# A change to a kernel

A Trainium2 kernel in raw Bass. Each change is traced through the code before it is run; then its result is given, and at the end why.

## The inputs

From the reference program:

~~~python
kernel_name = 'mk_seq_preln_d1_jaxref_r8_92be91'
_drawn_inputs = setup_inputs
def setup_inputs(seed: int=0):
    np.random.seed(seed)
    _w = jnp.asarray
    def _L0_attn_setup():
        import jax, jax.numpy as jnp
        import numpy as np
        B, L, D = (2, 256, 256)
        H, HK = (32, 8)
        HD = D // H
        W = 128
        key = jax.random.key(seed)
        ks = jax.random.split(key, 5)
        s = 1.0 / np.sqrt(D).astype(np.float32)
        return {'x': jax.random.normal(ks[0], (B, L, D), jnp.float32), 'wq': jax.random.normal(ks[1], (D, D), jnp.float32) * s, 'wk': jax.random.normal(ks[2], (D, HK * HD), jnp.float32) * s, 'wv': jax.random.normal(ks[3], (D, HK * HD), jnp.float32) * s, 'wo': jax.random.normal(ks[4], (D, D), jnp.float32) * s}
    _L0_attn_in = _L0_attn_setup()
    def _L0_ffn_setup():
        import jax, jax.numpy as jnp
        import numpy as np
        E, TOPK, H, I, NSH = (8, 2, 256, 640, 2)
        B, S = (2, 128)
        key = jax.random.key(seed)
        ks = jax.random.split(key, 8)
        sc = 0.02
        return {'x': jax.random.normal(ks[0], (B, S, H), dtype=jnp.float32), 'w_router': jax.random.normal(ks[1], (E, H), dtype=jnp.float32), 'wg': jax.random.normal(ks[2], (E, I, H), dtype=jnp.float32) * sc, 'wu': jax.random.normal(ks[3], (E, I, H), dtype=jnp.float32) * sc, 'wd': jax.random.normal(ks[4], (E, H, I), dtype=jnp.float32) * sc, 'sg': jax.random.normal(ks[5], (NSH, I, H), dtype=jnp.float32) * sc, 'su': jax.random.normal(ks[6], (NSH, I, H), dtype=jnp.float32) * sc, 'sd': jax.random.normal(ks[7], (NSH, H, I), dtype=jnp.float32) * sc}
    _L0_ffn_in = _L0_ffn_setup()
    _d = {'L0_attn_x': _L0_attn_in['x'], 'L0_attn_wq': _L0_attn_in['wq'], 'L0_attn_wk': _L0_attn_in['wk'], 'L0_attn_wv': _L0_attn_in['wv'], 'L0_attn_wo': _L0_attn_in['wo'], 'L0_ffn_w_router': _L0_ffn_in['w_router'], 'L0_ffn_wg': _L0_ffn_in['wg'], 'L0_ffn_wu': _L0_ffn_in['wu'], 'L0_ffn_wd': _L0_ffn_in['wd'], 'L0_ffn_sg': _L0_ffn_in['sg'], 'L0_ffn_su': _L0_ffn_in['su'], 'L0_ffn_sd': _L0_ffn_in['sd']}
    _x0 = _d['L0_attn_x']
    _d['L0_attn_x'] = jax.random.normal(jax.random.fold_in(jax.random.key(seed), 1), (2, 1024, 256), dtype=_x0.dtype)
    del _x0
    return _d
def setup_inputs(seed=0):
    import zlib
    import numpy as np
    out = dict(_drawn_inputs(seed))
    spreads = {}
    factors = {'L0_ffn_w_router': 3.41, 'L0_ffn_wg': 2.991, 'L0_ffn_wu': 2.963, 'L0_ffn_wd': 2.961}
    for name, (base, spread) in spreads.items():
        noise = np.random.default_rng([zlib.crc32(name.encode()), seed]).standard_normal(out[name].shape)
        drawn = base * np.exp(spread * noise) if base else spread * noise
        out[name] = jnp.asarray(drawn.astype(out[name].dtype))
    for name, factor in factors.items():
        out[name] = (out[name] * factor).astype(out[name].dtype)
    return out
~~~

## The kernel

This version passes the check below. Parts that the changes do not touch are left out, as marked.

~~~python
from contextlib import ExitStack
import numpy as np
import concourse.bass as bass
from concourse import mybir
P = 128
B, L, D = 2, 1024, 256
T = B * L
NT = T // P
H, KV, HD = 32, 8, 8
REP = H // KV
BAND = 128
E, TOPK, I, NSH = 8, 2, 640, 2
KD = D // P
KI = I // P
NC = 4
CT = T // NC
TPC = CT // P
NG = B * KV
# ... lines 19 to 27 left out
NTILE = TOPK * T // P + E
NSLOT = NTILE * P
ALU = mybir.AluOpType
ACT = mybir.ActivationFunctionType
AX = mybir.AxisListType.X
F32 = mybir.dt.float32
BF16 = mybir.dt.bfloat16
I32 = mybir.dt.int32
U32 = mybir.dt.uint32
ds = bass.ds
QC, KT = L // 512, L // P
UNITS = QC * KT
# ... lines 40 to 43 left out
FIRST = 1
# ... lines 45 to 51 left out
    qc, kt = divmod(u, KT)
# ... lines 53 to 62 left out
def build(nc, x, wq, wk, wv, wo, wr, wexp, wsh, out):
    q_scr = nc.dram_tensor("q_scr", [PARTS, NG, HD, REP * L], BF16).ap()
# ... lines 65 to 72 stand in the diff
            return ctx.enter_context(nc.sbuf_tensor(name, shape, dt))[tuple(slice(None) for _ in shape)]
# ... lines 74 to 80 stand in the diff
        rstd = sb("rstd", [P, TPC])
        wo_sb = sb("wo_sb", [P, KD, D])
        wr_sb = sb("wr_sb", [P, KD, E])
        logits = sb("logits", [P, NT, E])
# ... lines 85 to 96 stand in the diff
        onesb = sb("onesb", [P, P], BF16)
        WEXP = KD * 2 * I + KI * D
        arena = sb("arena", [P, E * WEXP])
        top = [0]
        def carve(n):
            a = arena[:, top[0]:top[0] + n]
            top[0] += n
            assert top[0] <= E * WEXP, top[0]
            return a
        wshare = sb("wshare", [P, NSH, WEXP])
        prob = carve(RING * 512).rearrange("p (c q) -> p c q", c=RING)
        ring_end = top[0]
        top[0] = 0
        xn1 = carve(2 * TPC * D).rearrange("p (s t d) -> p s t d", s=2, d=D)
        x1T = carve(2 * KD * CT).rearrange("p (s k t) -> p s k t", s=2, k=KD)
# ... lines 112 to 127 stand in the diff
        wv_sb = carve(KD * KV * HD).rearrange("p (k n) -> p k n", k=KD)
        vaug = carve(NG * KT * 32).rearrange("p (g t c) -> p g t c", g=NG, t=KT)
# ... lines 130 to 137 stand in the diff
        norms = carve(NC)
        norm = carve(1)
        norm_row = carve(6)
        flag = carve(1).bitcast(I32)
        shift_by = carve(1)
# ... lines 143 to 149 stand in the diff
            n = int(np.prod(shape))
            a = wshare[:, :, :].rearrange("p j n -> p (j n)")[:, top_w[0]:top_w[0] + n]
            top_w[0] += n
            assert top_w[0] <= NSH * WEXP
            return a
        xsb = carve_w(2, D).rearrange("p (s d) -> p s d", s=2)
        xsT = carve_w(2, KD, P).rearrange("p (s k t) -> p s k t", s=2, k=KD)
        gact = carve_w(2, I).rearrange("p (s i) -> p s i", s=2)
# ... lines 158 to 172 stand in the diff
        s_ready, s_free, masked, p_free, acc_free = (sem(n) for n in ("s_ready", "s_free", "masked", "p_free", "acc_free"))
        v_staged = sem("v_staged")
# ... lines 175 to 190 stand in the diff
        a_sq, a_norm, u_norm, u_top, u_root, u_row, u_bias, u_flag = (sem(n) for n in (
            "a_sq", "a_norm", "u_norm", "u_top", "u_root", "u_row", "u_bias", "u_flag"))
# ... lines 193 to 199 stand in the diff
        QK_STORE = 16 * 3
        STACK_IN = 16 * 2 * PARTS
        PAIR_IN = STACK_IN + 16
        block = ctx.enter_context(nc.Block())
        def wait_apart(eng, what, value):
            eng.wait_ge(what, value)
            eng.sem_inc(apart, 1)
        def layernorm(eng, src, dst, base, n0, xn_done, round_):
            n = n0
            for t in range(TPC):
                nc.vector.bn_stats(stats[:, t, :], src(t)).then_inc(dve_step, 1)
                n += 1
            for t in range(TPC):
                wait_apart(eng, dve_step, base + n0 + t + 1)
                nc.vector.bn_aggr(meanvar[:, t, :], stats[:, t, :]).then_inc(dve_step, 1)
                n += 1
            eng.wait_ge(dve_step, base + n)
            nc.vector.tensor_scalar(rstd[:, :], meanvar[:, :, 1], EPS, None, ALU.add).then_inc(ln_var, 1)
# ... lines 218 to 220 left out
            eng.wait_ge(dve_step, base + n)
# ... lines 222 to 227 left out
            last.then_inc(xn_done, 1)
            return n
# ... lines 230 to 236 stand in the diff
                             x[b * L:(b + 1) * L, :].rearrange("(t p) d -> p t d", p=P)).then_inc(x_half[b], 16)
            for dst, w in ((wq_sb, wq), (wk_sb, wk), (wv_sb, wv), (wo_sb, wo), (wr_sb, wr)):
                sp.dma_start(dst, w.rearrange("(k p) n -> p k n", p=P)).then_inc(w_in, 16)
            for j in range(NSH):
                sp.dma_start(wshare[:, j, :], wsh[j]).then_inc(wsh_in, 16)
            sp.wait_ge(zero_ready, 1)
            for n in range(2):
# ... lines 244 to 252 stand in the diff
                    for m in range(3):
                        sp.wait_ge(a_p2, (b * QC + qc) * 3 + m + 1)
                        rows = (q_rows[:, ds(b * (H * HD) + m * P, P), qc * CT:(qc + 1) * CT] if m < 2 else
                                k_scr[:, ds(b * (KV * HD), KV * HD), qc * CT:(qc + 1) * CT])
                        r = P if m < 2 else KV * HD
                        sp.dma_start(rows.rearrange("a r t -> r a t"), parts[0:r, qc, m, :, :]).then_inc(qk_stored[qc], 16)
            for qc in range(QC):
                sp.wait_ge(qk_stored[qc], B * QK_STORE + FIRST)
            sp.wait_ge(shift_stored, 32 + FIRST)
            sp.wait_ge(const, N_CONST)
            def load_stack(n, s, sems):
                for r in range(PARTS):
                    sp.dma_start(qst[r * 24:(r + 1) * 24, s, :, :],
                                 q_scr[:, ds(n, 1)].rearrange("a o d x -> (o a) d x")).then_inc(sems, 16)
# ... lines 267 to 270 left out
            with sp.If(sp.value_load(flag[0:1, 0:1], min_val=0, max_val=1) > 0):
# ... lines 272 to 278 left out
                sp.wait_ge(m_scores, NG * REP * KT + FIRST)
            def load_pair(n, s):
                load_stack(n, s, st_in[s])
                sp.dma_start(qst[ROWS:ROWS + SHIFT_ROWS, s, :, :],
                             shift_scr[ds(n, 1)].rearrange("o a (h t) q -> (o a) h (t q)", h=REP)).then_inc(st_in[s], 16)
            def store_acc(n, qc):
                sp.wait_ge(acc_free, n * QC + (2 + qc + 1))
                for h in range(REP):
                    sp.dma_start(o_scr[qc, ds(n, 1), h, :, :].rearrange("o r t -> (o r) t"),
                                 osb[32 * h:32 * h + 2 * HD, qc, :]).then_inc(o_stored[qc], 16)
# ... lines 289 to 295 left out
                    store_acc(n, 1)
            load_pair(0, 0)
# ... lines 298 to 344 stand in the diff
            def step(ins):
                n[0] += 1
# ... lines 347 to 349 left out
            nc.gpsimd.affine_select(out=ident[:, :], in_=ident[:, :], compare_op=ALU.not_equal, fill=1.0, base=0,
                                    pattern=[[-1, P]], channel_multiplier=1).then_inc(first_const, 1)
            nc.gpsimd.memset(zero[:, :], 0.0).then_inc(zero_ready, 1)
            step(nc.gpsimd.memset(headsum[:, :, :], 1.0))
            for w, rows in enumerate((REP * HD, HD)):
                step(nc.gpsimd.affine_select(out=headsum[:, w, :], in_=headsum[:, w, :], compare_op=ALU.is_ge, fill=0.0,
                                             base=0, pattern=[[-rows, 32]], channel_multiplier=1))
                nc.gpsimd.affine_select(out=headsum[:, w, :], in_=headsum[:, w, :], compare_op=ALU.is_ge, fill=0.0,
                                        base=rows - 1, pattern=[[rows, 32]], channel_multiplier=-1) \
                    .then_inc(first_const, 1)
            step(nc.gpsimd.memset(vaug[:, :, :, :], 0.0))
            nc.gpsimd.memset(vaug[:, :, :, HD:2 * HD], 1.0).then_inc(first_const, 1)
            nc.gpsimd.memset(qst[:, :, :, :].bitcast(F32), 0.0).then_inc(const, 1)
            nc.gpsimd.memset(kst[:, :, :], 1.0).then_inc(const, 1)
            nc.gpsimd.memset(ones_row[:, :], 1.0).then_inc(const, 1)
            step(nc.gpsimd.memset(before[:, :], 1.0))
            nc.gpsimd.affine_select(out=before[:, :], in_=before[:, :], compare_op=ALU.is_gt, fill=0.0, base=0,
                                    pattern=[[1, P]], channel_multiplier=-1).then_inc(const, 1)
# ... lines 368 to 374 stand in the diff
            wide = (2 * KT - 1) * P
            step(nc.gpsimd.memset(bandmask[:, :], MASKED))
            step(nc.gpsimd.affine_select(out=bandmask[:, :], in_=bandmask[:, :], compare_op=ALU.is_gt, fill=0.0,
                                         base=(KT - 1) * P, pattern=[[-1, wide]], channel_multiplier=1))
            nc.gpsimd.affine_select(out=bandmask[:, :], in_=bandmask[:, :], compare_op=ALU.is_ge, fill=0.0,
                                    base=BAND - (KT - 1) * P, pattern=[[1, wide]], channel_multiplier=-1) \
                .then_inc(band_ready, 1)
            with pool.Fori(0, NG) as n_:
                for u in range(UNITS):
                    for qt, own in masked_tiles(u):
                        wait_apart(pool, s_free, n_ * NGR + (2 + last_group(u) + 1))
                        c0 = u * REP % RING
                        ap = prob[:, c0:c0 + REP, qt * P:(qt + 1) * P]
                        last = nc.gpsimd.affine_select(
# ... lines 389 to 415 stand in the diff
            def root(n):
                act.wait_ge(ln_var, n)
# ... lines 418 to 437 left out
            act.sem_inc(p_free, UNITS)
            with act.Fori(0, NG) as n:
                for k, (c, m) in enumerate(GROUPS):
                    back, u = freed_by(k)
                    act.wait_ge(p_free, n * UNITS + (UNITS * (1 - back) + u + 1))
# ... lines 443 to 445 left out
                        bias=shift_by[:, 0:1], scale=SCALE).then_inc(s_free, 1)
            def x2_out(c):
# ... lines 448 to 459 stand in the diff
                        x2_out(c + 1)
            root(NC + 1)
            x2_out(0)
            with act.Fori(0, NC - 1) as c:
# ... lines 464 to 469 stand in the diff
                nc.scalar.copy(xsT[:, p, :, :], ps[:, 7, 0:D].rearrange("p (k t) -> p k t", k=KD)).then_inc(e_xT, 1)
            def gate(j, p):
# ... lines 472 to 482 left out
            gate(NTILE - 1, 1)
        @block.vector
        def _(dve):
# ... lines 486 to 491 stand in the diff
            dve.wait_ge(first_const, N_FIRST)
            with dve.Fori(0, B) as b:
                for qc in range(QC):
# ... lines 495 to 497 left out
                for qc in range(QC):
                    c = b * QC + qc
                    dve.wait_ge(a_v, c + 1)
                    nc.vector.tensor_copy(vaug[:, ds(b * KV, KV), qc * TPC:(qc + 1) * TPC, 0:HD],
                                          ps[:, 5, 0:TPC * KV * HD].rearrange("p (t g d) -> p g t d", t=TPC, g=KV)) \
                        .then_inc(a_vsb, 1)
                    for m in range(3):
                        r = P if m < 2 else KV * HD
                        dve.wait_ge(a_p0, c * 3 + m + 1)
                        nc.vector.tensor_tensor(rem[0:r, qc, m, :], ps[0:r, 2 + m, :], parts[0:r, qc, m, 0, :],
                                                ALU.subtract).then_inc(a_rem, 1)
# ... lines 509 to 534 left out
            base = NC * A_DVE
# ... lines 536 to 557 left out
            def pair_out(g, s, more):
                for qc in range(QC):
                    dve.wait_ge(p_free, g * UNITS + (UNITS + (qc + 1) * KT))
                    dve.wait_ge(o_stored[qc], g * (16 * REP) + FIRST)
                    nc.vector.tensor_copy(osb[:, qc, :], ps[:, 6 + qc, :]).then_inc(acc_free, 1)
                if more:
                    stage_values(g + 2, s)
            stage_values(0, 0)
            stage_values(1, 1)
# ... lines 567 to 574 stand in the diff
            def normalize(c):
                dve.wait_ge(c_in, c * 64 + 64)
                nc.vector.reciprocal(denom, denom).then_inc(dve_step, 1)
                dve.wait_ge(dve_step, c * C_DVE + (first_base + 1))
                nc.vector.tensor_tensor(numer, numer, denom, ALU.mult).then_inc(c_oT, 1)
            def new_rows(c):
                n = 1
                for t in range(TPC):
                    dve.wait_ge(c_proj, c * 2 + (t // 2 + 1 + FIRST))
                    nc.vector.tensor_tensor(x_rows(c, t), x_rows(c, t), ps[:, 6 + t // 2, t % 2 * D:(t % 2 + 1) * D],
# ... lines 585 to 591 stand in the diff
            def xT_copy(c):
                dve.wait_ge(c_tp, c + 1)
                dve.wait_ge(c_xT, c * KD + KD)
                nc.vector.tensor_copy(xTc, ps[:, 6:8, :]).then_inc(c_xTc, 1)
            def logits_out(c):
                dve.wait_ge(c_lg, c + 1)
                nc.vector.tensor_scalar(logits[:, ds(c * TPC, TPC), :],
# ... lines 599 to 613 stand in the diff
                        xT_copy(c + 1)
                    if more and q == 6:
# ... lines 616 to 631 stand in the diff
                count[0] += 1
                ins.then_inc(dve_step, 1)
# ... lines 634 to 640 stand in the diff
                link(nc.vector.tensor_scalar(score, rt[:, 0], 1.0, None, ALU.add))
                link(nc.vector.reciprocal(score, score))
                def best(s, m, one):
# ... lines 644 to 652 left out
                nc.vector.tensor_copy(selb[:, :, :], sel).then_inc(r_sel, 1)
# ... lines 654 to 657 left out
            def place():
                dve.wait_ge(r_rank, 1)
# ... lines 660 to 663 left out
                for sh in (1, 2, 4, 8):
                    link(nc.vector.tensor_copy(scan[1 - a][:, 0:sh], scan[a][:, 0:sh]))
                    link(nc.vector.tensor_tensor(scan[1 - a][:, sh:NT], scan[a][:, sh:NT], scan[a][:, 0:NT - sh], ALU.add))
                    a = 1 - a
                link(nc.vector.tensor_tensor(pre, scan[a], total, ALU.subtract))
# ... lines 669 to 675 stand in the diff
                a = 0
                for sh in (1, 2, 4):
                    link(nc.vector.tensor_copy(ends[1 - a][:, 0:sh], ends[a][:, 0:sh]))
                    link(nc.vector.tensor_tensor(ends[1 - a][:, sh:E], ends[a][:, sh:E], ends[a][:, 0:E - sh], ALU.add))
                    a = 1 - a
                link(nc.vector.tensor_tensor(start, ends[a], ntile, ALU.subtract))
# ... lines 682 to 698 stand in the diff
                                        ps[:, 0:3, :].rearrange("p b n -> p (b n)")[:, I:2 * I], ALU.mult) \
                    .then_inc(e_hid, 1)
            def hT_out(j, p):
# ... lines 702 to 729 stand in the diff
            pe.wait_ge(w_in, 16 * 5)
            with pe.Fori(0, B) as b:
                for qc in range(QC):
# ... lines 733 to 739 left out
                    pe.wait_ge(a_xT, c * KD + KD)
# ... lines 741 to 826 left out
            def project(c):
                pe.wait_ge(c_oT, c + 1)
                pe.wait_ge(c_lsb, c + FIRST)
                for t in range(TPC):
# ... lines 831 to 834 left out
                    if t % 2:
                        last.then_inc(c_proj, 1)
            def transpose_rows(c):
                pe.wait_ge(c_xn, c + 1)
# ... lines 839 to 850 left out
            def ranks():
                pe.wait_ge(r_sel, 1)
# ... lines 853 to 858 stand in the diff
                for half in range(2):
                    for k in range(KD):
                        o = k * 2 * I + half * I + (q % KI) * P
# ... lines 862 to 875 stand in the diff
            def shared(c, more):
                for q in range(STEPS):
                    shared_up(c, q)
                    if more and q == 1:
                        project(c + 1)
# ... lines 881 to 893 stand in the diff
            pe.wait_ge(wsh_in, 16 * NSH)
            with pe.Fori(0, NC - 1) as c:
                shared(c, True)
# ... lines 897 to 904 stand in the diff
                pe.wait_ge(e_in[p], half * 16 + 16)
# ... lines 906 to 908 left out
                last.then_inc(e_tx, 1)
            PIECES = [(n0, min(512, 2 * I - n0)) for n0 in range(0, 2 * I, 512)]
            def routed_up(j, p, e, pieces, done):
                if not done:
                    pe.wait_ge(e_xT, j + 1 + FIRST)
                    pe.wait_ge(e_hid, j + FIRST)
# ... lines 915 to 957 left out
_OUT = ((B, L, D), "float32")
def kernel(**inputs):
# ... lines 960 to 976 left out
    }
# ... lines 978 to 984 stand in the diff
~~~

## The check

Each version is built for the chip and then run in the instruction-level simulator with its race detector on. The run must end, and the outputs must be finite and agree with the reference within bounds. A version can fail by a data race, a semaphore race, a deadlock, NaN or inf, wrong values, a read of memory that it has not written, or a refusal by the build. The simulator fills memory that was never written with NaN and refuses most reads of bytes that still belong to an earlier tile.

## Change 1, to the kernel above

~~~diff
--- before.py
+++ after.py
@@ -65,8 +65,7 @@
     k_scr = nc.dram_tensor("k_scr", [PARTS, NG * HD, L], BF16).ap()
     shift_scr = nc.dram_tensor("shift_scr", [NG, SHIFT_ROWS, REP * KT, P], BF16).ap()
     o_scr = nc.dram_tensor("o_scr", [QC, NG, REP, 2 * HD, CT], F32).ap()
-    slots_in = nc.dram_tensor("slots_in", [NSLOT, D], F32).ap()
-    slots_out = nc.dram_tensor("slots_out", [NSLOT, D], F32).ap()
+    xn_scr = nc.dram_tensor("xn_scr", [T + P, D], F32).ap()
     ctx = ExitStack()
     with ctx:
         def sb(name, shape, dt=F32):
@@ -74,7 +73,7 @@
         def sem(name):
             return ctx.enter_context(nc.semaphore(name))
         xres = sb("xres", [P, NT, D])
-        xn2 = sb("xn2", [P, NT, D])
+        x2T = sb("x2T", [P, KD, T])
         ident = sb("ident", [P, P])
         stats = sb("stats", [P, TPC, 6])
         meanvar = sb("meanvar", [P, TPC, 2])
@@ -85,12 +84,21 @@
         rt = sb("rt", [P, 10, NT, E])
         per_t = sb("per_t", [P, 8, NT])
         per_e = sb("per_e", [P, 6, E])
-        slot_ix = sb("slot_ix", [P, TOPK, NT], I32)
+        from_tile = sb("from_tile", [P, NT, NTILE + 1])
+        token_less_T = sb("token_less_T", [P, NT])
+        slot_w = sb("slot_w", [P, NTILE])
+        slot_from = sb("slot_from", [P, NTILE], I32)
+        slot_to = sb("slot_to", [P, NTILE], I32)
+        slot_f = sb("slot_f", [P, NTILE])
+        row_no = sb("row_no", [P, NTILE])
+        column = sb("column", [P, P])
+        now_from = sb("now_from", [P, 2], I32)
+        now_to = sb("now_to", [P, 2], I32)
         cmp = sb("cmp", [P, NTILE, E])
         tile_ef = sb("tile_ef", [P, NTILE])
         tile_e = sb("tile_e", [P, NTILE], I32)
         steps = sb("steps", [P, NTILE])
-        steps128 = sb("steps128", [P, NT])
+        tile_starts = sb("tile_starts", [P, NTILE + 1])
         prio = sb("prio", [P, NT, E])
         selb = sb("selb", [P, NT, E], BF16)
         before = sb("before", [P, P], BF16)
@@ -112,16 +120,19 @@
         rem = carve(2 * 3 * CT).rearrange("p (s m t) -> p s m t", s=2, m=3)
         parts = carve(2 * 3 * PARTS * CT // 2).bitcast(BF16).rearrange("p (s m a t) -> p s m a t", s=2, m=3, a=PARTS)
         assert top[0] <= ring_end
-        FAR = 4
-        HR = 5
+        FAR = 6
+        HR = 3
         top[0] = FAR * WEXP
         numer = carve(KD * CT).rearrange("p (k t) -> p k t", k=KD)
         denom = carve(KD * CT).rearrange("p (k t) -> p k t", k=KD)
         xnc = carve(TPC * D).rearrange("p (t d) -> p t d", d=D)
         xTc = carve(KD * CT).rearrange("p (k t) -> p k t", k=KD)
-        x2T = carve(KD * T).rearrange("p (k t) -> p k t", k=KD)
         hsh = carve(HR * CT).rearrange("p (s t) -> p s t", s=HR)
         gsh = carve(2 * CT).rearrange("p (s t) -> p s t", s=2)
+        last_hsh = x2T[:, 0, 0:HR * CT].rearrange("p (s t) -> p s t", s=HR)
+        last_gsh = xres[:, 0:TPC, :].rearrange("p t d -> p (t d)").rearrange("p (s t) -> p s t", s=2)
+        pos_hot = xres[:, TPC:3 * TPC, :].rearrange("p t d -> p (t d)").rearrange("p (t q) -> p t q", t=NT)
+        tile_hot = x2T[:, 1, 0:2 * NT * NTILE].rearrange("p (t v j) -> p t v j", t=NT, v=2)
         top[0] = ring_end
         wq_sb = carve(KD * D).rearrange("p (k n) -> p k n", k=KD)
         wk_sb = carve(KD * KV * HD).rearrange("p (k n) -> p k n", k=KD)
@@ -130,8 +141,11 @@
         vst = carve(2 * KT * 32).rearrange("p (s t c) -> p s t c", s=2, t=KT)
         qst = carve(2 * REP * L // 2).bitcast(BF16).rearrange("p (s h q) -> p s h q", s=2, h=REP)
         kst = carve(2 * L // 2).bitcast(BF16).rearrange("p (s k) -> p s k", s=2)
+        assert top[0] <= FAR * WEXP
+        top[0] = FAR * WEXP
         bandmask = carve((2 * KT - 1) * P)
         maxjunk = carve(2 * L).rearrange("p (s k) -> p s k", s=2)
+        assert top[0] >= FAR * WEXP + 2 * KD * CT
         rowmax = carve(REP * KT)
         headsum = carve(2 * 32 // 2).bitcast(BF16).rearrange("p (w c) -> p w c", w=2)
         squares = carve(2 * 3 * CT // 2).bitcast(BF16).rearrange("p (s m t) -> p s m t", s=2, m=3)
@@ -143,7 +157,7 @@
         ones_row = carve(P)
         shift = carve(SHIFT_ROWS * P // 2).bitcast(BF16).rearrange("p (a q) -> p a q", a=SHIFT_ROWS)
         osb = carve(QC * 512).rearrange("p (s q) -> p s q", s=QC)
-        zero = carve(4 * D)
+        zero = carve(D)
         wall = arena[:, :].rearrange("p (e n) -> p e n", e=E)
         top_w = [0]
         def carve_w(*shape):
@@ -158,15 +172,13 @@
         hid = carve_w(2, I).rearrange("p (s i) -> p s i", s=2)
         hidT = carve_w(2, KI, P).rearrange("p (s k t) -> p s k t", s=2, k=KI)
         ysb = carve_w(2, D).rearrange("p (s d) -> p s d", s=2)
-        GS = 4
-        ygat = carve_w(GS, TOPK, D).rearrange("p (s k d) -> p s k d", s=GS, k=TOPK)
         ps = ctx.enter_context(nc.psum_tensor("ps", [P, 8, 512], F32))[:, :, :]
         w_in, const = sem("w_in"), sem("const")
         dve_step, pool_step = sem("dve_step"), sem("pool_step")
         a_xn, a_tp, a_xT, a_proj, a_v, a_vsb = (sem(n) for n in ("a_xn", "a_tp", "a_xT", "a_proj", "a_v", "a_vsb"))
         a_p0, a_rem, a_p1, a_p2 = (sem(n) for n in ("a_p0", "a_rem", "a_p1", "a_p2"))
         qk_stored = [sem("qk_stored0"), sem("qk_stored1")]
-        zeroed, shift_stored = sem("zeroed"), sem("shift_stored")
+        shift_stored = sem("shift_stored")
         m_in, m_scores, m_free, m_t, m_shift = (sem(n) for n in ("m_in", "m_scores", "m_free", "m_t", "m_shift"))
         m_step = sem("m_step")
         st_in = [sem("st_in0"), sem("st_in1")]
@@ -175,16 +187,15 @@
         o_stored = [sem("o_stored0"), sem("o_stored1")]
         c_in, c_oT, c_proj, c_xn, c_kept, c_tp = (sem(n) for n in ("c_in", "c_oT", "c_proj", "c_xn", "c_kept", "c_tp"))
         c_xT, c_xTc, c_lg, c_lsb = (sem(n) for n in ("c_xT", "c_xTc", "c_lg", "c_lsb"))
-        r_exp, r_sel, r_rank, r_slots, r_tiles, scattered = (sem(n) for n in (
-            "r_exp", "r_sel", "r_rank", "r_slots", "r_tiles", "scattered"))
+        r_exp, r_sel, r_rank, r_hot, r_table, r_tiles, r_index = (sem(n) for n in (
+            "r_exp", "r_sel", "r_rank", "r_hot", "r_table", "r_tiles", "r_index"))
         wsh_in, wexp_lo, wexp_hi = sem("wsh_in"), sem("wexp_lo"), sem("wexp_hi")
         s_gu, s_act, s_hid, s_down, s_out = (sem(n) for n in ("s_gu", "s_act", "s_hid", "s_down", "s_out"))
         e_in = [sem("e_in0"), sem("e_in1")]
         e_tx, e_xT, e_gu, e_act, e_hid, e_th, e_hT, e_mm, e_y = (sem(n) for n in (
             "e_tx", "e_xT", "e_gu", "e_act", "e_hid", "e_th", "e_hT", "e_mm", "e_y"))
-        e_stored = [sem("e_stored0"), sem("e_stored1")]
-        y_in = [sem(f"y_in{s}") for s in range(GS)]
-        y_used, out_stored = sem("y_used"), sem("out_stored")
+        row_out = [sem(f"row_out{c}") for c in range(NC)]
+        e_added, y_free, now_ix, padded = sem("e_added"), sem("y_free"), sem("now_ix"), sem("padded")
         apart = sem("apart")
         ln_var, ln_sd = sem("ln_var"), sem("ln_sd")
         first_const, zero_ready, x_half = sem("first_const"), sem("zero_ready"), [sem("x_half0"), sem("x_half1")]
@@ -193,7 +204,7 @@
         u_shift, u_step, a_normax = sem("u_shift"), sem("u_step"), sem("a_normax")
         band_ready = sem("band_ready")
         N_FIRST = 5
-        N_CONST = 8
+        N_CONST = 11
         A_LN = 2 * TPC + 1 + TPC - 1
         A_DVE = A_LN
         C_DVE = 1 + TPC + 2 * TPC + 1 + TPC - 1
@@ -230,7 +241,7 @@
         @block.sync
         def _(sp):
             for one in (*qk_stored, m_scores, shift_stored, *o_stored, c_proj, c_kept, m_shift, s_hid, s_out, e_xT,
-                        e_hid, e_hT, e_y, *e_stored, a_vsb, a_normax, c_lsb):
+                        e_hid, e_hT, e_y, a_vsb, a_normax, c_lsb):
                 sp.sem_inc(one, FIRST)
             for b in range(B):
                 sp.dma_start(xres[:, b * KT:(b + 1) * KT, :],
@@ -244,9 +255,8 @@
                 sp.dma_start(shift_scr[n * 8:(n + 1) * 8].rearrange("n a r q -> (n a r) q")
                              .rearrange("(p x) q -> p (x q)", p=P),
                              zero.bitcast(BF16)[:, 0:512]).then_inc(shift_stored, 16)
-            for n in range(NTILE // 4):
-                sp.dma_start(slots_in[4 * P * n:4 * P * (n + 1), :].rearrange("(t p) d -> p t d", p=P),
-                             zero.rearrange("p (t d) -> p t d", d=D)).then_inc(zeroed, 16)
+            for rows in (xn_scr, out):
+                sp.dma_start(rows[T:T + P, :], zero).then_inc(padded, 16)
             q_rows = q_scr.rearrange("a n d (h l) -> a (n d h) l", l=L)
             with sp.Fori(0, B) as b:
                 for qc in range(QC):
@@ -298,47 +308,38 @@
             load_pair(1, 1)
             with sp.Fori(0, NG // 2 - 1) as it:
                 pair_io(it, False)
+            def load_sums(c):
+                b, qc = divmod(c, QC)
+                for k in range(KD):
+                    for part, dst in ((0, numer), (1, denom)):
+                        n0 = b * KV + k * (KV // 2)
+                        sp.dma_start(dst[:, k, :], o_scr[qc, n0:n0 + KV // 2, :, part * HD:(part + 1) * HD, :]
+                                     .rearrange("n h d t -> (n h) d t")).then_inc(c_in, 16)
+            sp.wait_ge(o_stored[0], 16 * REP * KV + FIRST)
+            load_sums(0)
             pair_io(NG // 2 - 1, True)
+            for c in range(1, NC):
+                b, qc = divmod(c, QC)
+                sp.wait_ge(o_stored[qc], 16 * REP * KV * (b + 1) + FIRST)
+                sp.wait_ge(c_proj, c * 2 + FIRST)
+                load_sums(c)
+            sp.wait_ge(p_free, (NG + 1) * UNITS)
             for qc in range(QC):
                 sp.wait_ge(o_stored[qc], 16 * REP * NG + FIRST)
-            sp.wait_ge(p_free, (NG + 1) * UNITS)
-            with sp.Fori(0, B) as b:
-                for qc in range(QC):
-                    c = b * QC + qc
-                    sp.wait_ge(c_proj, c * 2 + FIRST)
-                    for k in range(KD):
-                        for part, dst in ((0, numer), (1, denom)):
-                            sp.dma_start(dst[:, k, :], o_scr[qc, ds(b * KV + k * (KV // 2), KV // 2), :,
-                                                             part * HD:(part + 1) * HD, :]
-                                         .rearrange("n h d t -> (n h) d t")).then_inc(c_in, 16)
             for e in range(FAR):
                 sp.dma_start(wall[:, e, :], wexp[e]).then_inc(wexp_lo, 16)
-            sp.wait_ge(s_down, NC)
-            sp.wait_ge(c_kept, NC + FIRST)
+            def store_rows(c):
+                sp.wait_ge(s_out, c * TPC + TPC + FIRST)
+                sp.dma_start(out[c * CT:(c + 1) * CT, :].rearrange("(t p) d -> p t d", p=P),
+                             xres[:, c * TPC:(c + 1) * TPC, :]).then_inc(row_out[c], 16)
+            for c in range(NC - 1):
+                store_rows(c)
+            sp.wait_ge(c_lsb, NC + FIRST)
+            sp.wait_ge(c_kept, 16 * NC + FIRST)
             for e in range(FAR, E):
                 sp.dma_start(wall[:, e, :], wexp[e]).then_inc(wexp_hi, 16)
-            sp.wait_ge(scattered, 16 * TOPK * NT)
-            def load_tile(j, p):
-                sp.dma_start(xsb[:, p, :], slots_in[ds(j * P, P), :]).then_inc(e_in[p], 16)
-            def store_tile(j, p):
-                sp.wait_ge(e_y, j + 1 + FIRST)
-                sp.dma_start(slots_out[ds(j * P, P), :], ysb[:, p, :]).then_inc(e_stored[p], 16)
-            load_tile(0, 0)
-            load_tile(1, 1)
-            with sp.Fori(0, NTILE // 2 - 1) as i:
-                for p in range(2):
-                    j = i * 2 + p
-                    sp.wait_ge(e_tx, j + 1)
-                    load_tile(j + 2, p)
-                    store_tile(j, p)
-            store_tile(NTILE - 2, 0)
-            store_tile(NTILE - 1, 1)
-            for p in range(2):
-                sp.wait_ge(e_stored[p], 16 * NTILE // 2 + FIRST)
-            for t in range(NT):
-                sp.wait_ge(y_used, t + 1)
-                sp.dma_start(out[t * P:(t + 1) * P, :], xres[:, t, :]).then_inc(out_stored, 16)
-            sp.wait_ge(out_stored, 16 * NT)
+            store_rows(NC - 1)
+            sp.wait_ge(e_added, 16 * NTILE)
         @block.gpsimd
         def _(pool):
             n = [0]
@@ -368,7 +369,13 @@
             nc.gpsimd.memset(onesb[:, :], 1.0).then_inc(const, 1)
             nc.gpsimd.iota(steps[:, :], [[1, NTILE]], base=0, channel_multiplier=0,
                            allow_small_or_imprecise_dtypes=True).then_inc(const, 1)
-            nc.gpsimd.iota(steps128[:, :], [[P, NT]], base=0, channel_multiplier=0,
+            nc.gpsimd.iota(row_no[:, :], [[0, NTILE]], base=0, channel_multiplier=1,
+                           allow_small_or_imprecise_dtypes=True).then_inc(const, 1)
+            nc.gpsimd.iota(column[:, :], [[1, P]], base=0, channel_multiplier=0,
+                           allow_small_or_imprecise_dtypes=True).then_inc(const, 1)
+            nc.gpsimd.iota(token_less_T[:, :], [[P, NT]], base=-T, channel_multiplier=1,
+                           allow_small_or_imprecise_dtypes=True).then_inc(const, 1)
+            nc.gpsimd.iota(tile_starts[:, :], [[P, NTILE + 1]], base=0, channel_multiplier=0,
                            allow_small_or_imprecise_dtypes=True).then_inc(const, 1)
             nc.gpsimd.iota(prio[:, :, :], [[0, NT], [-1, E]], base=E, channel_multiplier=0,
                            allow_small_or_imprecise_dtypes=True).then_inc(const, 1)
@@ -389,27 +396,38 @@
                             out=ap, in_=ap, compare_op=ALU.is_ge if own else ALU.is_gt, fill=0.0, base=0,
                             pattern=[[0, REP], [-1 if own else 1, P]], channel_multiplier=1 if own else -1)
                         last.then_inc(masked, 1)
-            with pool.Fori(0, NC) as c:
-                pool.wait_ge(c_xn, c + 1)
-                nc.gpsimd.tensor_copy(xn2[:, ds(c * TPC, TPC), :], xnc).then_inc(c_kept, 1)
-            pool.wait_ge(c_kept, NC + FIRST)
-            pool.wait_ge(zeroed, 16 * NTILE // 4)
-            pool.wait_ge(r_slots, TOPK)
-            for k in range(TOPK):
-                for t in range(NT):
-                    nc.gpsimd.indirect_dma_start(
-                        out=slots_in, out_offset=bass.IndirectOffsetOnAxis(ap=slot_ix[:, k, t:t + 1].bitcast(U32), axis=0),
-                        in_=xn2[:, t, :], in_offset=None).then_inc(scattered, 16)
-            for p in range(2):
-                pool.wait_ge(e_stored[p], 16 * NTILE // 2 + FIRST)
-            for t in range(NT):
-                if t >= GS:
-                    pool.wait_ge(y_used, t - GS + 1)
-                for k in range(TOPK):
-                    nc.gpsimd.indirect_dma_start(
-                        out=ygat[:, t % GS, k, :], out_offset=None, in_=slots_out,
-                        in_offset=bass.IndirectOffsetOnAxis(ap=slot_ix[:, k, t:t + 1].bitcast(U32), axis=0)) \
-                        .then_inc(y_in[t % GS], 16)
+            def stage(dst, src, n):
+                nc.gpsimd.tensor_copy(dst, src).then_inc(now_ix, 1)
+                pool.wait_ge(now_ix, n)
+            def gather(j, p, n):
+                stage(now_from[:, p:p + 1], slot_from[:, ds(j, 1)], n)
+                nc.gpsimd.indirect_dma_start(
+                    out=xsb[:, p, :], out_offset=None, in_=xn_scr,
+                    in_offset=bass.IndirectOffsetOnAxis(ap=now_from[:, p:p + 1].bitcast(U32), axis=0)).then_inc(e_in[p], 16)
+            def add(j, p, n):
+                pool.wait_ge(e_y, j + 1 + FIRST)
+                stage(now_to[:, p:p + 1], slot_to[:, ds(j, 1)], n)
+                nc.gpsimd.indirect_dma_start(
+                    out=out, in_=ysb[:, p, :], in_offset=None, compute_op=ALU.add,
+                    out_offset=bass.IndirectOffsetOnAxis(ap=now_to[:, p:p + 1].bitcast(U32), axis=0)).then_inc(e_added, 16)
+                pool.wait_ge(e_added, j * 16 + 16)
+                pool.sem_inc(y_free, 1)
+            pool.wait_ge(c_kept, 16 * NC + FIRST)
+            pool.wait_ge(padded, 32)
+            pool.wait_ge(r_index, 2)
+            pool.wait_ge(s_down, NC)
+            gather(0, 0, 1)
+            gather(1, 1, 2)
+            for c in range(NC):
+                pool.wait_ge(row_out[c], 16)
+            with pool.Fori(0, NTILE // 2 - 1) as i:
+                for p in range(2):
+                    j = i * 2 + p
+                    pool.wait_ge(e_tx, j + 1)
+                    gather(j + 2, p, i * 4 + (p * 2 + 3))
+                    add(j, p, i * 4 + (p * 2 + 4))
+            add(NTILE - 2, 0, NTILE * 2 - 1)
+            add(NTILE - 1, 1, NTILE * 2)
         @block.scalar
         def _(act):
             act.sem_inc(s_free, 2)
@@ -448,12 +466,14 @@
                 act.wait_ge(c_tp, c + 1)
                 for k in range(KD):
                     nc.scalar.copy(x2T[:, k, ds(c * CT, CT)], ps[:, 6 + k, :]).then_inc(c_xT, 1)
+                act.dma_start(xn_scr[ds(c * CT, CT), :].rearrange("(t p) d -> p t d", p=P), xnc).then_inc(c_kept, 16)
             STEPS = NSH * KI
             def shared(c, more):
                 for q in range(STEPS):
                     act.wait_ge(s_gu, c * STEPS + (q + 1))
                     act.wait_ge(s_hid, c * STEPS + max(q - 1, 0) + FIRST)
-                    nc.scalar.activation(gsh[:, q % 2, :], ps[:, 2 * (q % 2), :], ACT.Silu).then_inc(s_act, 1)
+                    nc.scalar.activation((gsh if more else last_gsh)[:, q % 2, :], ps[:, 2 * (q % 2), :],
+                                         ACT.Silu).then_inc(s_act, 1)
                     if more and q == 1:
                         root(c + (NC + 2))
                     if more and q == 4:
@@ -464,6 +484,7 @@
                 shared(c, True)
             act.wait_ge(c_lsb, NC + FIRST)
             nc.scalar.activation(rt[:, 0, :, :], logits[:, :, :], ACT.Exp, scale=-1.0).then_inc(r_exp, 1)
+            act.wait_ge(row_out[0], 16)
             shared(NC - 1, False)
             def xT_out(j, p):
                 act.wait_ge(e_tx, j + 1)
@@ -486,6 +507,7 @@
             dve.sem_inc(m_free, 2)
             dve.sem_inc(a_p1, 3)
             dve.sem_inc(acc_free, 2)
+            dve.sem_inc(y_free, 2)
             nc.vector.memset(squares[KV * HD:P, :, 2, :], 0.0).then_inc(first_const, 1)
             dve.wait_ge(x_half[0], 16)
             dve.wait_ge(x_half[1], 16)
@@ -567,8 +589,6 @@
             with dve.Fori(0, NG // 2 - 1) as it:
                 for s in range(2):
                     pair_out(it * 2 + s, s, True)
-            for s in range(2):
-                pair_out(NG - 2 + s, s, False)
             def x_rows(c, t):
                 return xres[:, ds(c * TPC + t, 1), :].rearrange("p o d -> p (o d)")
             first_base = base
@@ -585,7 +605,7 @@
                                             ALU.add).then_inc(dve_step, 1)
                     n += 1
                 dve.wait_ge(dve_step, c * C_DVE + (first_base + n))
-                wait_apart(dve, c_kept, c + FIRST)
+                wait_apart(dve, c_kept, c * 16 + FIRST)
                 n = layernorm(dve, lambda t: x_rows(c, t), lambda t: xnc[:, t, :], c * C_DVE + first_base, n, c_xn,
                               c + (NC + 1))
                 assert n == C_DVE, (n, C_DVE)
@@ -599,15 +619,15 @@
                                         ps[:, 6, 0:TPC * E].rearrange("p (t e) -> p t e", t=TPC), LEAST, None,
                                         ALU.max).then_inc(c_lsb, 1)
             STEPS = NSH * KI
-            def shared(c, more, select, place):
+            def shared(c, more, select=None, place=None, slot_rows=None, slot_table=None):
                 if more:
                     normalize(c + 1)
                 else:
                     select()
                 for q in range(STEPS):
                     dve.wait_ge(s_act, c * STEPS + (q + 1))
-                    nc.vector.tensor_tensor(hsh[:, q % HR, :], gsh[:, q % 2, :], ps[:, 2 * (q % 2) + 1, :], ALU.mult) \
-                        .then_inc(s_hid, 1)
+                    nc.vector.tensor_tensor((hsh if more else last_hsh)[:, q % HR, :], (gsh if more else last_gsh)[:, q % 2, :],
+                                            ps[:, 2 * (q % 2) + 1, :], ALU.mult).then_inc(s_hid, 1)
                     if more and q == 1:
                         new_rows(c + 1)
                     if more and q == 4:
@@ -616,16 +636,22 @@
                         logits_out(c + 1)
                     if not more and q == 1:
                         place()
+                    if not more and q in (2, 3):
+                        slot_rows(q - 2)
+                    if not more and q == 5:
+                        slot_table()
                 dve.wait_ge(s_down, c + 1)
                 for t in range(TPC):
                     nc.vector.tensor_tensor(x_rows(c, t), x_rows(c, t), ps[:, 4 + t // 2, t % 2 * D:(t % 2 + 1) * D],
                                             ALU.add).then_inc(s_out, 1)
             normalize(0)
+            for s in range(2):
+                pair_out(NG - 2 + s, s, False)
             new_rows(0)
             xT_copy(0)
             logits_out(0)
             with dve.Fori(0, NC - 1) as c:
-                shared(c, True, None, None)
+                shared(c, True)
             base += NC * C_DVE
             count = [base]
             def link(ins):
@@ -634,7 +660,7 @@
                 dve.wait_ge(dve_step, count[0])
             score, eq, first, second, s2, sel, pre = (rt[:, i] for i in range(1, 8))
             scan = [rt[:, 8], rt[:, 9]]
-            m1, m2, top, wsum, w1, w2, slotf = (per_t[:, i] for i in range(7))
+            m1, m2, top, wsum, w1, w2, slot0, slot1 = (per_t[:, i] for i in range(8))
             over = lambda v: v.unsqueeze(2).to_broadcast([P, NT, E])
             def select():
                 dve.wait_ge(r_exp, 1)
@@ -669,7 +695,7 @@
                 ntile, end0, end1, start = (per_e[:, i] for i in range(4))
                 link(nc.vector.tensor_tensor(cmp[:, 0:NT, :].rearrange("p k e -> p e k"),
                                              scan[a][:, NT - 1].unsqueeze(2).to_broadcast([P, E, NT]),
-                                             steps128[:, :].unsqueeze(1).to_broadcast([P, E, NT]), ALU.is_gt))
+                                             tile_starts[:, 0:NT].unsqueeze(1).to_broadcast([P, E, NT]), ALU.is_gt))
                 link(nc.vector.reduce_sum(ntile, cmp[:, 0:NT, :].rearrange("p k e -> p e k"), AX))
                 link(nc.vector.tensor_copy(end0, ntile))
                 ends = [end0, end1]
@@ -682,17 +708,43 @@
                 link(nc.vector.tensor_scalar(start, start, float(P), None, ALU.mult))
                 link(nc.vector.tensor_tensor(pre, pre, start.unsqueeze(1).to_broadcast([P, NT, E]), ALU.add))
                 link(nc.vector.tensor_tensor(pre, pre, rank, ALU.add))
-                for k, one in enumerate((first, second)):
+                for slot, one in ((slot0, first), (slot1, second)):
                     link(nc.vector.tensor_tensor(eq, pre, one, ALU.mult))
-                    link(nc.vector.reduce_sum(slotf, eq, AX))
-                    nc.vector.tensor_copy(slot_ix[:, k, :], slotf).then_inc(r_slots, 1)
-                    dve.wait_ge(r_slots, k + 1)
+                    link(nc.vector.reduce_sum(slot, eq, AX))
                 link(nc.vector.tensor_tensor(cmp[:, :, :], ends[a].unsqueeze(1).to_broadcast([P, NTILE, E]),
                                              steps[:, :].unsqueeze(2).to_broadcast([P, NTILE, E]), ALU.is_le))
                 link(nc.vector.reduce_sum(tile_ef[:, :], cmp[:, :, :], AX))
                 link(nc.vector.tensor_scalar(tile_ef[:, :], tile_ef[:, :], float(E - 1), None, ALU.min))
                 nc.vector.tensor_copy(tile_e[:, :], tile_ef[:, :]).then_inc(r_tiles, 1)
-            shared(NC - 1, False, select, place)
+            def slot_rows(k):
+                slot, w, tiles = (slot0, slot1)[k], (w1, w2)[k], wsum
+                over_tiles = lambda v, n: v.unsqueeze(2).to_broadcast([P, NT, n])
+                if k:
+                    dve.wait_ge(r_table, 1)
+                else:
+                    dve.wait_ge(row_out[1], 16)
+                    dve.wait_ge(row_out[2], 16)
+                link(nc.vector.tensor_tensor(from_tile[:, :, :], over_tiles(slot, NTILE + 1),
+                                             tile_starts[:, :].unsqueeze(1).to_broadcast([P, NT, NTILE + 1]), ALU.is_ge))
+                link(nc.vector.reduce_sum(tiles, from_tile[:, :, 1:], AX))
+                link(nc.vector.scalar_tensor_tensor(out=slot, in0=tiles, scalar=-float(P), in1=slot, op0=ALU.mult, op1=ALU.add))
+                link(nc.vector.tensor_tensor(tile_hot[:, :, 1, :], from_tile[:, :, 0:NTILE], from_tile[:, :, 1:],
+                                             ALU.subtract))
+                nc.vector.tensor_tensor(pos_hot, column[:, :].unsqueeze(1).to_broadcast([P, NT, P]),
+                                        slot.unsqueeze(2).to_broadcast([P, NT, P]), ALU.is_equal).then_inc(r_hot, 1)
+                link(nc.vector.tensor_tensor(tile_hot[:, :, 0, :], tile_hot[:, :, 1, :], over_tiles(token_less_T[:, :], NTILE),
+                                             ALU.mult))
+                nc.vector.tensor_tensor(tile_hot[:, :, 1, :], tile_hot[:, :, 1, :], over_tiles(w, NTILE), ALU.mult) \
+                    .then_inc(r_hot, 1)
+            def slot_table():
+                dve.wait_ge(r_table, TOPK)
+                link(nc.vector.tensor_copy(slot_w[:, :], ps[:, 6, NTILE:2 * NTILE]))
+                link(nc.vector.tensor_scalar(slot_f[:, :], ps[:, 6, 0:NTILE], 0.0, None, ALU.is_equal))
+                link(nc.vector.tensor_tensor(slot_f[:, :], slot_f[:, :], row_no[:, :], ALU.mult))
+                link(nc.vector.tensor_tensor(slot_f[:, :], slot_f[:, :], ps[:, 6, 0:NTILE], ALU.add))
+                nc.vector.tensor_scalar(slot_to[:, :], slot_f[:, :], float(T), None, ALU.add).then_inc(r_index, 1)
+                nc.vector.tensor_scalar(slot_from[:, :], ps[:, 6, 0:NTILE], float(T), None, ALU.add).then_inc(r_index, 1)
+            shared(NC - 1, False, select, place, slot_rows, slot_table)
             def up(j, p):
                 dve.wait_ge(e_act, j + 1)
                 nc.vector.tensor_tensor(hid[:, p, :], gact[:, p, :],
@@ -702,28 +754,22 @@
                 dve.wait_ge(e_th, j + 1)
                 nc.vector.tensor_copy(hidT[:, p, :, :].rearrange("p k t -> p (k t)"),
                                       ps[:, 4:6, :].rearrange("p b n -> p (b n)")[:, 0:I]).then_inc(e_hT, 1)
-            def y_out(j, p, half):
+            def y_out(j, p):
                 dve.wait_ge(e_mm, j + 1)
-                dve.wait_ge(e_stored[p], half * 16 + FIRST)
-                nc.vector.tensor_copy(ysb[:, p, :], ps[:, 6, 0:D]).then_inc(e_y, 1)
+                wait_apart(dve, y_free, j + 1)
+                nc.vector.tensor_scalar(ysb[:, p, :], ps[:, 6, 0:D], slot_w[:, ds(j, 1)], None, ALU.mult).then_inc(e_y, 1)
             up(0, 0)
             with dve.Fori(0, NTILE // 2 - 1) as i:
                 for p in range(2):
                     j = i * 2 + p
                     hT_out(j, p)
                     up(j + 1, 1 - p)
-                    y_out(j, p, i)
+                    y_out(j, p)
             hT_out(NTILE - 2, 0)
             up(NTILE - 1, 1)
-            y_out(NTILE - 2, 0, NTILE // 2 - 1)
+            y_out(NTILE - 2, 0)
             hT_out(NTILE - 1, 1)
-            y_out(NTILE - 1, 1, NTILE // 2 - 1)
-            for t in range(NT):
-                dve.wait_ge(y_in[t % GS], 16 * TOPK * (t // GS + 1))
-                link(nc.vector.scalar_tensor_tensor(out=xres[:, t, :], in0=ygat[:, t % GS, 0, :], scalar=w1[:, t:t + 1],
-                                                    in1=xres[:, t, :], op0=ALU.mult, op1=ALU.add))
-                nc.vector.scalar_tensor_tensor(out=xres[:, t, :], in0=ygat[:, t % GS, 1, :], scalar=w2[:, t:t + 1],
-                                               in1=xres[:, t, :], op0=ALU.mult, op1=ALU.add).then_inc(y_used, 1)
+            y_out(NTILE - 1, 1)
         @block.tensor
         def _(pe):
             pe.wait_ge(first_const, N_FIRST)
@@ -853,6 +899,12 @@
                 sel = selb[:, :, :].rearrange("p t e -> p (t e)")
                 nc.tensor.matmul(ps[:, 6, 0:NT * E], before[:, :], sel, start=True, stop=True)
                 nc.tensor.matmul(ps[:, 7, 0:NT * E], onesb[:, :], sel, start=True, stop=True).then_inc(r_rank, 1)
+            def slot_products(k):
+                for t in range(NT):
+                    last = nc.tensor.matmul(ps[:, 6, 0:2 * NTILE], pos_hot[:, t, :],
+                                            tile_hot[:, t, :, :].rearrange("p v j -> p (v j)"),
+                                            start=(k == 0 and t == 0), stop=(k == TOPK - 1 and t == NT - 1))
+                last.then_inc(r_table, 1)
             STEPS = NSH * KI
             def shared_up(c, q):
                 pe.wait_ge(s_hid, c * STEPS + max(q - 1, 0) + FIRST)
@@ -862,14 +914,14 @@
                         last = nc.tensor.matmul(ps[:, 2 * (q % 2) + half, :], wshare[:, q // KI, o:o + P],
                                                 x2T[:, k, ds(c * CT, CT)], start=(k == 0), stop=(k == KD - 1))
                 last.then_inc(s_gu, 1)
-            def shared_down(c, q):
+            def shared_down(c, q, more):
                 if q == 0:
                     pe.wait_ge(s_out, c * TPC + FIRST)
                 pe.wait_ge(s_hid, c * STEPS + (q + 1) + FIRST)
                 o = KD * 2 * I + (q % KI) * D
                 for t in range(TPC):
                     last = nc.tensor.matmul(ps[:, 4 + t // 2, t % 2 * D:(t % 2 + 1) * D],
-                                            hsh[:, q % HR, t * P:(t + 1) * P], wshare[:, q // KI, o:o + D],
+                                            (hsh if more else last_hsh)[:, q % HR, t * P:(t + 1) * P], wshare[:, q // KI, o:o + D],
                                             start=(q == 0 and t % 2 == 0), stop=(q == STEPS - 1), skip_group_check=True)
                 if q == STEPS - 1:
                     last.then_inc(s_down, 1)
@@ -881,13 +933,16 @@
                     if not more and q == 1:
                         ranks()
                     if q >= 2:
-                        shared_down(c, q - 2)
+                        shared_down(c, q - 2, more)
+                    if not more and q in (3, 4):
+                        pe.wait_ge(r_hot, (q - 2) * 2)
+                        slot_products(q - 3)
                     if more and q == 4:
                         transpose_rows(c + 1)
                     if more and q == 6:
                         router(c + 1)
-                shared_down(c, STEPS - 2)
-                shared_down(c, STEPS - 1)
+                shared_down(c, STEPS - 2, more)
+                shared_down(c, STEPS - 1, more)
             project(0)
             transpose_rows(0)
             router(0)
@@ -897,8 +952,8 @@
             shared(NC - 1, False)
             pe.wait_ge(s_out, NC * TPC + FIRST)
             pe.wait_ge(r_tiles, 1)
-            pe.wait_ge(wexp_lo, 16 * 4)
-            pe.wait_ge(wexp_hi, 16 * 4)
+            pe.wait_ge(wexp_lo, 16 * 6)
+            pe.wait_ge(wexp_hi, 16 * 2)
             def expert(j):
                 return pe.value_load(tile_e[0:1, ds(j, 1)], min_val=0, max_val=E - 1)
             def routed_xT(j, p, half):
@@ -978,7 +1033,7 @@
     arrays = {k: np.ascontiguousarray(v) for k, v in arrays.items()}
     nc = bacc.Bacc("TRN2", target_bir_lowering=False, num_devices=1)
     args = [nc.dram_tensor(k, v.shape, mybir.dt.from_np(v.dtype), kind="ExternalInput").ap() for k, v in arrays.items()]
-    args.append(nc.dram_tensor("out", (T, D), F32, kind="ExternalOutput").ap())
+    args.append(nc.dram_tensor("out", (T + P, D), F32, kind="ExternalOutput").ap())
     build(nc, *args)
     r = run_bass_kernel_spmd(nc, [arrays], core_ids=[0])
-    return r.results[0]["out"].reshape(_OUT[0])
+    return r.results[0]["out"][:T].reshape(_OUT[0])
~~~

### Trace

**Step 1. Hunks in order.**
- DRAM: `slots_in`, `slots_out` go; `xn_scr` [2176, 256] comes; `out` grows to 2176 rows.
- SBUF: `xn2` out, `x2T` in as its own tensor; new slot tables; `steps128` becomes `tile_starts`.
- Arena: `FAR` 4→6, `HR` 5→3; `x2T` leaves; `last_hsh`, `last_gsh`, `pos_hot`, `tile_hot` alias `x2T` and `xres`; `bandmask` onward restarts at `FAR * WEXP`; `zero` shrinks to D.
- Semaphores: `zeroed`, `e_stored`, `y_in`, `y_used` and others go; `row_out`, `e_added`, `y_free`, `now_ix`, `padded`, `r_hot`, `r_table`, `r_index` come; `N_CONST` 11; `c_kept` counts by 16.
- SP: pad stores; `load_sums(0)` before the last `pair_io`; the full `o_stored` wait moves down; `store_rows`.
- Pool: gather and accumulate per tile. ACT: stores `xnc`, uses `last_gsh`.
- DVE: `normalize(0)` before the last two `pair_out`; `slot_rows`, `slot_table`; scaled `y_out`.
- PE: `slot_products` into bank 6; `wexp` waits 6 and 2.

**Step 2. Does SBUF hold it?** NTILE = 2·2048/128 + 8 = 40, WEXP = 3840. Arena 122,880 B, `wshare` 30,720, `xres` and `x2T` 16,384 each, `rt` 5,120, `from_tile` 16·41·4 = 2,624, the rest near 8.5 KB: about 202,700 B. The Trainium skill's SBUF page gives roughly 208 KiB usable, so about 10 KB remain.

**Step 3. Arena offsets, in floats.** FAR·WEXP = 23040. Late set: `numer` 23040, `denom` 24064, `xnc` 25088, `xTc` 26112, `hsh` 27136, `gsh` 28672–29696. Attention set from the same start: `bandmask` 23040 (1920), `maxjunk` 24960 (2048), `rowmax` 27008 (32), `headsum` 27040 (32), `squares` 27072 (1536), `norms` through `shift_by` 28608 (13), `ones_row` 28621 (128), `shift` 28749, `osb`, `zero`. The zero store fills 8 groups with 128·512 elements, so SHIFT_ROWS = 2 and `shift` takes 128. `osb` is then 28877–29901 and `zero` ends at 30157, below 30720. The assert 27008 ≥ 25088 holds. RING is in left-out lines, so `top[0] <= FAR * WEXP` cannot be evaluated exactly; RING = 24 gives 22784. Two overlaps need an order: `numer`/`denom` over `bandmask`, and `gsh` over `osb`.

**Step 4. Is the early `load_sums(0)` read ordered?** SP has issued the stores of groups 0–13. `pair_out(13)` waited `o_stored[qc] >= 13*64 + 1`, and its `acc_free` let SP store group 13. Groups 0–12 have landed, so groups 0–7 of `o_scr[0]` are complete. The wait for 513 is already met. The only printed need for `bandmask` lies ahead of the pair loop; the left-out score lines are not guessed at.

**Step 5. What did the old order give the end of attention?** Formerly SP waited `o_stored[qc] >= 16 * REP * NG + FIRST` before any load of sums. Every `c_in`, hence `normalize(0)`, `c_oT`, `project(0)` and all later work, followed the landing of group 15's store. DVE also ran `pair_out(15)` before `normalize(0)`. Both orders are changed, so each has to be looked for in other lines.

**Step 6. Can `gsh` be written while group 15's `osb` is being stored?** `store_acc(15, qc)` reads `osb[32 * h:32 * h + 2 * HD, qc, :]` by DMA and posts `o_stored[qc]`. In chunk 0, ACT writes `gsh[:, 0, :]`, floats 28672–29184, and `gsh[:, 1, :]`, up to 29696. `osb` for qc 0 is 28877–29389 and for qc 1 is 29389–29901, so both halves are hit, on all 128 partitions.

ACT's waits for q=0 are `s_gu >= 1` and `s_hid >= FIRST`. `s_gu` comes from `shared_up(0, 0)`, after `project(0)`, `new_rows(0)`, the transposes and `x2_out(0)`. That chain holds `c_in >= 64`, from loads issued before group 14 or 15 is stored, and DVE's `pair_out(15)`. `pair_out(15)` waits `o_stored >= 15*64 + 1`, which covers stores through group 14 only. Group 15's completion is 1025. Its printed waiters are SP's: `load_sums(2)` for qc 0, `load_sums(3)` for qc 1, and the loop before the `wexp` loads. The first of these feeds `normalize(2)`, inside `shared(1)`. Chunk 0's first two ACT writes (q=0 and q=1) therefore have no path from that DMA's completion. SP having issued the DMA is not completion. This is an unordered SBUF read and write.

**Step 7. Does `project(0)` wait for `pair_out(15)`?** `pair_out` reads `ps[:, 6 + qc, :]`; `new_rows` reads `ps[:, 6 + t // 2, ...]`, so `project` writes banks 6 and 7. Its waits are `c_oT >= 1` and `c_lsb >= FIRST`, the latter met at start by SP. `c_oT` now comes from `normalize(0)`, ahead of `pair_out(14)` and `pair_out(15)`. The `acc_free` seed of 2 fits a PE wait that covers the previous group; the attention part of PE is left out, and a closing wait there was not needed before. On the printed lines, PE finishes group 15, raises `p_free`, and may start bank 7 while DVE copies it. The Trainium skill's PSUM page calls that overlap a collision, not an arbitration. A second suspicion of the same kind.

**Step 8. Alias buffers for the last chunk.** `last_gsh` is `xres` chunk 0; ACT waits `row_out[0]`. `pos_hot` is chunks 1 and 2; DVE waits `row_out[1]` and `[2]`. `last_hsh` uses `x2T` columns 0–1535 and `tile_hot` 0–1279, while chunk 3 reads 1536–2047. All stay apart.

**Step 9. Slot products.** DVE at q=2 raises `r_hot` to 2; PE at q=3 runs `slot_products(0)`; DVE at q=3 waits `r_table` 1; PE at q=4 waits 4. No cycle. Bank 6's ranks are consumed in `place()` first. Real entries are token−2048, never 0, so empty slots map to row 2048 for reads and 2048+p for adds, distinct within a DMA, with weight 0.

**Step 10. Tile loop.** `now_ix` runs 1, 2, then 3–6 at i=0, 75–78 at i=18, then 79 and 80. `y_out(2)` needs `y_free` 3, raised after add 0 has landed. Each add waits `e_added` before the next, so accumulates never overlap. `N_CONST` gains exactly three iotas. These counts agree.

**Step 11. Weighing.** The routing rewrite traces through. The hoisted load and `normalize(0)` drop one order and perhaps a second: group 15's `osb` store against chunk 0's `gsh` write, with no covering line, and perhaps bank 7's copy against `project(0)`, resting partly on left-out lines. The bank conflict would be met first in time; the `osb` one stands on printed lines for every schedule. Both are data races, so the forecast is that the race detector stops this version.

Verdict before the run: it fails with a data race (chance of passing: 12 in 100).

### Result

The version failed with a data race.

~~~text
RaceCondition: Single-core race (core 0)
WRITE(arena) without proper synchronization with prior op READ(arena) that updates o_stored0 to 977, but this WRITE only waited on o_stored0 >= 961. The prior op is SDMA packets on HWDGE queue of SP (qSPDynamicHW) engines 0,1,2,3,4,5,6,7,8,9,10,11,12,13,14,15 (#261 on engine 0).
Prior Instruction I-426 :  SP DMACopy wait:S[acc_free]>=33 out=[dt.float32@o_scr_set+491520:[[512, 16], [1, 512]]] in=[dt.float32@arena_set+28877:[[30720, 16], [1, 512]]] queue=qSPDynamicHW mode=Copy oob_is_err=True cce_op=AluOpType.bypass single_packet=False ant_dge_precooked=True  update:S[o_stored0]+=16
Current Instruction I-945 : ACT Activation wait:S[s_hid]>=R[Activation_tmp_941] out=[dt.float32@arena_set+28672:[[30720, 128], [1, 512]]] in=[dt.float32@ps_set:[[4096, 128], [1, 512]], 0, 1, 0] func=ActivationFunctionType.Silu  update:S[s_act]++1
~~~

## Trying a fix

Step 6 found it: I-945 writes `gsh[:, 0, :]` at 28672 over `osb` at 28877, which I-426 reads; completion of that head raises `o_stored0` from 961 to 977. ACT needs both final counts, 1025. Step 7's suspected bank overlap may be the same lost order; PE gets `acc_free` 34.

~~~diff
--- before.py
+++ after.py
@@ -481,4 +481,6 @@
             root(NC + 1)
             x2_out(0)
+            for qc in range(QC):
+                act.wait_ge(o_stored[qc], 16 * REP * NG + FIRST)
             with act.Fori(0, NC - 1) as c:
                 shared(c, True)
@@ -944,4 +946,5 @@
                 shared_down(c, STEPS - 2, more)
                 shared_down(c, STEPS - 1, more)
+            pe.wait_ge(acc_free, NG * QC + 2)
             project(0)
             transpose_rows(0)
~~~

ACT now holds both complete `o_stored` counts before its first `gsh` write, and PE holds both last `osb` copies before banks 6 and 7 are rewritten. The values 1025 and 34 are the final ones, so no later increment can disturb them. SP's stores and DVE's `pair_out(15)` do not depend on `project(0)`, so no cycle appears. `load_sums(0)` stays early. A fault hidden in the later routing part is the main risk. Chance of passing: 77 in 100.

The patched version passed the check.

The run confirms that ACT's waits close the reported race, and the fault is cured; the patched version was not run on a chip. Chunk 0's Silu work can no longer overlap the last stores. The PE wait rests on left-out lines, and the failing run passed `project(0)` without reporting a bank conflict, so "the same lost order" is unproven there and no run tested that hunk alone. The `o_stored` waits could also stand in PE before the first `shared_up`.

## Why change 1 failed

The deciding rule is in the Trainium skill's DMA page: only the full completion count shows that a DMA is done, and issue order does not. Before the change, SP's full `o_stored` wait stood ahead of every load of sums, so chunk 0's `gsh` write came after group 15's stores. With step 3's example RING, the old `gsh` (26112–27136) did not even lie on the old `osb` (28621–29645): the changed layout put one on the other, and the hoisted load dropped the order. On a chip the late store could copy Silu values into `o_scr`. The long chain between makes that rare, but nothing forbids it.

The trace in hindsight. The forecast was right, and step 6 decided it.

Step 3 is false in "Two overlaps need an order": `denom` (24064–25088) also reaches `maxjunk` (24960 on), `xnc` lies on `maxjunk`, `xTc` (26112–27136) runs from `maxjunk` over `rowmax` and `headsum` into `squares`, and `hsh` (27136–28672) runs from `squares` over `shift_by` into `ones_row`. `gsh` (28672–29696) also lies on the end of `ones_row` and on all of `shift`, besides `osb`.

Step 11 is false in "The bank conflict would be met first in time": I-945 comes after `project(0)`, and the run reached it with no bank conflict reported. "Both are data races" was therefore shown for the `osb` pair alone.

Step 7 rested on left-out PE lines. The patched version adds a PE wait there, so its pass does not show whether those lines already close bank 7. RING in step 3 is an example value.

To carry over. When a load is hoisted above a full DMA-completion wait, list every buffer whose reuse relied on that wait, and compare the arena ranges of still-pending store sources with the first writes the hoist now permits.
